# A change to a kernel

A Trainium2 kernel in Tile for eight cores. Each change is traced through the code before it is run; then its result is given, and at the end why.

## The inputs

From the reference program:

~~~python
kernel_name = 'mk_flamingo_gated_d1_seqx_r4_1e1a6c'
~~~

The reference program's inputs, by name, type and shape, before any split over the cores:

~~~text
x: bfloat16 [8, 256, 512]
ctx_2048: bfloat16 [8, 256, 512]
g_xattn: bfloat16 [1]
g_ffn: bfloat16 [1]
L0_xattn_theta_w: bfloat16 [128, 256]
L0_xattn_theta_b: bfloat16 [128]
L0_xattn_phi_w: bfloat16 [128, 256]
L0_xattn_phi_b: bfloat16 [128]
L0_xattn_g_w: bfloat16 [128, 256]
L0_xattn_g_b: bfloat16 [128]
L0_xattn_ln_gamma: bfloat16 [128, 512]
L0_xattn_ln_beta: bfloat16 [128, 512]
L0_xattn_out_w: bfloat16 [256, 128]
L0_xattn_out_b: bfloat16 [256]
L0_ffn_w1: bfloat16 [2048, 512]
L0_ffn_w2: bfloat16 [2048, 512]
L0_ffn_w3: bfloat16 [512, 2048]
~~~

## The kernel

This version passes the check below.

~~~python
from concourse import mybir
from concourse import bass
from concourse.kernels.custom_comms.operand import get_peer_info
from concourse.libnrt import ArmIdentity
from concourse.masks import make_identity
A = mybir.AluOpType
F = mybir.ActivationFunctionType
X = mybir.AxisListType.X
XY = mybir.AxisListType.XY
ET = mybir.EngineType
bf = mybir.dt.bfloat16
f32 = mybir.dt.float32
f16 = mybir.dt.float16
u16 = mybir.dt.uint16
MAGIC = 1536.0
WMAGIC = 192.0
ARMS = 512
PA = {(arm.node_id_4, arm.logical): arm.pa for arm in (ArmIdentity(k, n=ARMS) for k in range(ARMS))}
CORES = ("core_a", "core_b", "hbm")
FLOOR_X = 1e-5 * (1e-5 * 1e-6) ** 0.5
FLOOR_H = 1e-5 * 1e-6**0.5
def input_shard_spec():
    return {
        "x": (CORES, None, None),
        "ctx_2048": (CORES, None, None),
        "L0_ffn_w1": (CORES, None),
        "L0_ffn_w2": (CORES, None),
        "L0_ffn_w3": (None, CORES),
    }
def kernel(tc, ins, outs):
    nc = tc.nc
    G = [list(range(8))]
    ins = {k: v[tuple(slice(None) for _ in v.shape)] for k, v in ins.items()}
    with (
        tc.sbuf_pool(name="sb", bufs=1) as sb,
        tc.psum_pool(name="ps", bufs=8) as ps,
        tc.manual_schedule(engines={ET.PE, ET.DVE, ET.Activation, ET.Pool, ET.SP}),
    ):
        bf_tile = lambda shape, name: sb.tile(shape, bf, name=name)
        wall = sb.tile([128, 8, 6], f32, name="wall")
        WR = [bf_tile([128, 8, 512], f"WR{i}") for i in range(4)] + [bf_tile([128, 8, 2, 512], "WR4")]
        Y = bf_tile([128, 2, 8, 512], "Y")
        loads = load(nc, ins, sb)
        with tc.collective(replica_groups=G, shared_outs=[wall[:], *(w[:] for w in WR), Y[:]], sems=12) as cc:
            body(tc, nc, cc, ins, outs[0][:, :, :], sb, ps, wall, WR, Y, loads)
def load(nc, ins, sb):
    V, S, P, T, D = nc.vector, nc.scalar, nc.gpsimd, nc.tensor, nc.sync
    x = ins["x"][0]
    ctx = ins["ctx_2048"][0]
    def st(shape, dt, name):
        return sb.tile(shape, dt, name=name)
    w1n = st([128, 2, 512], bf, "w1n")
    w2n = [st([128, 512], bf, f"w2n{i}") for i in range(2)]
    w3n = st([128, 4, 256], bf, "w3n")
    xt = st([128, 2, 512], bf, "xt")
    ct = st([128, 2, 512], bf, "ct")
    wth = st([128, 256], bf, "wth")
    wph = st([128, 256], bf, "wph")
    wg = st([128, 256], bf, "wg")
    wo = st([128, 2, 128], bf, "wo")
    gam = st([128, 512], bf, "gam")
    bet = st([128, 512], bf, "bet")
    thb = st([128, 1], bf, "thb")
    phb = st([128, 1], bf, "phb")
    gb = st([1, 128], bf, "gb")
    ob = st([128, 2], bf, "ob")
    gts = st([128, 2], bf, "gts")
    xv = x.rearrange("(a p) t -> p a t", p=128)
    idb = st([128, 128], bf, "idb")
    D.dma_start(out=xt[:, 0], in_=xv[:, 0])
    S.dma_start(out=xt[:, 1], in_=xv[:, 1])
    D.dma_start(out=wph[:], in_=ins["L0_xattn_phi_w"])
    S.dma_start(out=wth[:], in_=ins["L0_xattn_theta_w"])
    D.dma_start(out=wg[:], in_=ins["L0_xattn_g_w"])
    D.dma_start(out=ct[:], in_=ctx.rearrange("(a p) t -> p a t", p=128))
    make_identity(nc, idb[:])
    P.dma_start(out=gb[:], in_=ins["L0_xattn_g_b"].unsqueeze(0))
    P.dma_start(out=thb[:], in_=ins["L0_xattn_theta_b"].unsqueeze(1))
    P.dma_start(out=phb[:], in_=ins["L0_xattn_phi_b"].unsqueeze(1))
    D.dma_start(out=w1n[:], in_=ins["L0_ffn_w1"].rearrange("(a p) t -> p a t", p=128))
    D.dma_start(out=w3n[:], in_=ins["L0_ffn_w3"].rearrange("(a p) t -> p a t", p=128))
    for i in range(2):
        D.dma_start(out=w2n[i][:], in_=ins["L0_ffn_w2"][i * 128 : (i + 1) * 128])
    D.dma_start(out=wo[:], in_=ins["L0_xattn_out_w"].rearrange("(a p) t -> p a t", p=128))
    D.dma_start(out=bet[:], in_=ins["L0_xattn_ln_beta"])
    D.dma_start(out=gam[:], in_=ins["L0_xattn_ln_gamma"])
    with nc.allow_non_contiguous_dma(reason="two bias columns"):
        D.dma_start(out=ob[:], in_=ins["L0_xattn_out_b"].rearrange("(a p) -> p a", p=128), allow_slow_non_contiguous=True)
    return w1n, w2n, w3n, xt, ct, wth, wph, wg, wo, gam, bet, thb, phb, gb, ob, gts, idb
def body(tc, nc, cc, ins, out, sb, ps, wall, WR, Y, loads):
    V, S, P, T, D = nc.vector, nc.scalar, nc.gpsimd, nc.tensor, nc.sync
    w1n, w2n, w3n, xt, ct, wth, wph, wg, wo, gam, bet, thb, phb, gb, ob, gts, idb = loads
    def st(shape, dt, name):
        return sb.tile(shape, dt, name=name)
    def bank(shape=(128, 512), dt=f32, name="bank"):
        return ps.tile(list(shape), dt, name=name, tag="bank")
    P.dma_start(out=gts[:, 0:1], in_=ins["g_xattn"].partition_broadcast(128))
    P.dma_start(out=gts[:, 1:2], in_=ins["g_ffn"].partition_broadcast(128))
    idh = st([128, 128], f16, "idh")
    onesb = st([128, 128], bf, "onesb")
    onesf = st([128, 128], f32, "onesf")
    onesm = st([128, 128], f32, "onesm")
    zb = st([128, 512], bf, "zb")
    mhalf = st([128, 4], f32, "mhalf")
    magic = st([128, 2], f32, "magic")
    epsv = st([128, 2], f32, "epsv")
    wabs = st([128, 6], f32, "wabs")
    gx = st([128, 4, 132], f16, "gx")
    V.memset(zb[:], 0.0)
    V.memset(onesb[:], 1.0)
    V.memset(onesf[:], 1.0)
    V.memset(onesm[:], 1.0 / (128 * 512))
    V.memset(mhalf[:], -0.5)
    V.memset(magic[:, 0:1], -MAGIC)
    V.memset(magic[:, 1:2], -WMAGIC)
    V.memset(wabs[:], 0.0)
    V.memset(gx[:, :, 128:132], 1.0)
    V.memset(epsv[:, 0:1], 0.0)
    V.memset(epsv[:, 1:2], 1e-5)
    V.tensor_copy(idh[:], idb[:])
    tg = st([128, 2], f32, "tg")
    dums = st([128, 1], f32, "dums")
    S.activation(dums[:], epsv[:, 0:1], F.Sqrt)
    def warm(p_, n):
        for _ in range(n):
            T.matmul(p_, lhsT=zb[:, 0:128], rhs=zb[:], start=True, stop=True)
    wTp = st([128, 2, 128], f16, "wTp")
    wTg = st([128, 2, 128], f16, "wTg")
    wTt = st([128, 2, 128], bf, "wTt")
    woT = st([128, 2, 128], f16, "woT")
    pth = bank(name="pth")
    warm(pth[:], 6)
    pTp = bank((128, 2, 128), bf, "pTp")
    for a in range(2):
        T.transpose(pTp[:, a, :], wph[:, a * 128 : (a + 1) * 128], idb[:])
    pT1 = bank((128, 2, 128), bf, "pT1")
    for a in range(2):
        T.transpose(pT1[:, a, :], wth[:, a * 128 : (a + 1) * 128], idb[:])
    warm(pth[:], 1)
    pTg = bank((128, 2, 128), bf, "pTg")
    for a in range(2):
        T.transpose(pTg[:, a, :], wg[:, a * 128 : (a + 1) * 128], idb[:])
    bs = st([128, 2, 6], f32, "bs")
    mv = st([128, 2, 2], f32, "mv")
    mu = st([128, 2], bf, "mu")
    nmu = st([128, 2], f32, "nmu")
    sd = st([128, 2], f32, "sd")
    rs = st([128, 2], f32, "rs")
    xc = st([128, 2, 512], f16, "xc")
    bph = st([128, 1], f32, "bph")
    aw = st([128, 3, 1024], bf, "aw")
    junk2 = st([128, 1024], bf, "junk2")
    csum = st([128, 2], f32, "csum")
    V.bn_stats(bs[:, 0, :], xt[:, 0, :])
    V.bn_stats(bs[:, 1, :], xt[:, 1, :])
    V.bn_aggr(mv[:, 0, :], bs[:, 0, :])
    V.bn_aggr(mv[:, 1, :], bs[:, 1, :])
    S.activation(sd[:], mv[:, :, 1], F.Sqrt, bias=epsv[:, 1:2])
    S.activation(dums[:], magic[:, 0:1], F.Exp)
    V.tensor_scalar(nmu[:], mv[:, :, 0], -1.0, None, op0=A.mult)
    for a in range(2):
        P.tensor_scalar(xc[:, a, :], xt[:, a, :], nmu[:, a : a + 1], 1.0, op0=A.add, op1=A.mult)
    V.tensor_copy(wTt[:], pT1[:])
    V.tensor_copy(mu[:], nmu[:])
    V.reciprocal(rs[:], sd[:])
    for a in range(2):
        V.tensor_scalar(wTp[:, a], pTp[:, a], rs[:, a : a + 1], None, op0=A.mult)
    for a in range(2):
        T.matmul(pth[:], lhsT=wTt[:, a, :], rhs=ct[:, a, :], start=a == 0, stop=a == 1)
    phi = [st([128, 256], f16, f"phi{i}") for i in range(2)]
    the = [st([128, 256], f16, f"the{i}") for i in range(2)]
    pmu = bank((128, 1), f32, "pmu")
    for a in range(2):
        T.matmul(pmu[:], lhsT=wTp[:, a], rhs=mu[:, a : a + 1], start=a == 0, stop=a == 1)
    pph = [bank((128, 256), f32, "pph") for _ in range(2)]
    for i in range(2):
        for a in range(2):
            T.matmul(pph[i][:], lhsT=wTp[:, a], rhs=xt[:, a, i * 256 : (i + 1) * 256], start=a == 0, stop=a == 1)
    for a in range(2):
        V.tensor_scalar(wTg[:, a], pTg[:, a], rs[:, a : a + 1], None, op0=A.mult)
    V.tensor_tensor(bph[:], phb[:], pmu[:], op=A.add)
    S.activation(the[0][:], pth[:, 0:256], F.Identity, bias=thb[:])
    pgx = bank((128, 4, 128), f32, "pgx")
    T.matmul(pgx[:], lhsT=onesb[0:1, :], rhs=gb[:].unsqueeze(1).to_broadcast([1, 4, 128]), start=True, stop=False, skip_group_check=True)
    def gmm(ss):
        for s in ss:
            for a in range(2):
                T.matmul(pgx[:, s, :], lhsT=xc[:, a, s * 128 : (s + 1) * 128], rhs=wTg[:, a],
                         start=False, stop=a == 1, skip_group_check=True)
    gmm((0, 1))
    pws = bank((128, 3), f32, "pws")
    wflat = {i: w[:].rearrange("p a t -> p (a t)") for i, w in ((0, w1n), (2, w3n))}
    def wabs1(i):
        V.tensor_scalar(aw[:, i, :].bitcast(u16), wflat[i].bitcast(u16), 0x7FFF, None, op0=A.bitwise_and)
    def wabs2(i):
        for c in range(8):
            T.matmul(pws[:, i : i + 1], lhsT=aw[:, i, c * 128 : (c + 1) * 128], rhs=onesb[:, 0:1],
                     start=i == 0 and c == 0, stop=c == 7, skip_group_check=True)
    V.tensor_scalar(phi[0][:], pph[0][:], bph[:], None, op0=A.add)
    S.activation(phi[1][:], pph[1][:], F.Identity, bias=bph[:])
    S.activation(the[1][:], pth[:, 256:512], F.Identity, bias=thb[:])
    wabs1(0)
    wabs1(2)
    nmx = st([128, 4], f32, "nmx")
    dg = st([128, 4, 128], bf, "dg")
    E = st([128, 4, 4, 128], f16, "E")
    rden = st([128, 4], f32, "rden")
    txT = st([128, 4, 128], f16, "txT")
    sqs = [st([128, 128], f16, f"sq{b}") for b in range(4)]
    Ssum = st([128, 5, 2], f32, "Ssum")
    V.memset(Ssum[:, 4, 0:1], 0.0)
    V.memset(Ssum[:, 4, 1:2], 512 * 1e-5)
    psc, pst, ptt = {}, {}, {}
    def scores(b):
        psc[b] = bank(name="psc")
        for i in range(2):
            T.matmul(psc[b][:, i * 256 : (i + 1) * 256], lhsT=the[b // 2][:, b % 2 * 128 : b % 2 * 128 + 128], rhs=phi[i][:],
                     start=i == 0, stop=True, skip_group_check=True)
    def scoresT(b):
        pst[b] = bank((128, 4, 128), f32, "pst")
        for s in range(4):
            T.matmul(pst[b][:, s, :], lhsT=phi[s // 2][:, s % 2 * 128 : s % 2 * 128 + 128],
                     rhs=the[b // 2][:, b % 2 * 128 : b % 2 * 128 + 128],
                     start=s == 0, stop=False, skip_group_check=True)
    def rowmax(b):
        V.tensor_reduce(nmx[:, b : b + 1], psc[b][:], axis=X, op=A.max, negate=True)
    def diag(b, E_=P):
        E_.tensor_scalar(dg[:, b, :], idb[:], nmx[:, b : b + 1], 1.0, op0=A.mult, op1=A.mult)
    def expo(b):
        T.matmul(pst[b][:], lhsT=onesb[:], rhs=dg[:, b, :].unsqueeze(1).to_broadcast([128, 4, 128]),
                 start=False, stop=True, skip_group_check=True)
        S.activation(E[:, b, :, :], pst[b][:], F.Exp)
    def values(b):
        ptt[b] = bank((128, 129), f32, "ptt")
        for s in range(4):
            T.matmul(ptt[b][:], lhsT=E[:, b, s, :], rhs=gx[:, s, 0:129], start=s == 0, stop=s == 3)
    def norm(b):
        S.activation(txT[:, b, :], ptt[b][:, 0:128], F.Copy, scale=rden[:, b : b + 1], accum_out=Ssum[:, b, 0:1])
    def vnorm(b):
        V.tensor_scalar(txT[:, b, :], ptt[b][:, 0:128], rden[:, b : b + 1], None, op0=A.mult, op1=A.add, accum_out=Ssum[:, b, 0:1])
    def flip(b):
        T.matmul(ptx[:, b * 128 : (b + 1) * 128], lhsT=txT[:, b, :], rhs=idh[:], start=True, stop=True, skip_group_check=True)
    def sstats(b):
        S.activation(sqs[b][:], txT[:, b, :], F.Square, accum_out=Ssum[:, b, 1:2])
    def stats(b):
        V.scalar_tensor_tensor(sqs[b][:], txT[:, b, :], 1.0, txT[:, b, :], op0=A.mult, op1=A.mult, accum_out=Ssum[:, b, 1:2])
    wsc = st([128, 3], f32, "wsc")
    wmean = st([128, 3], f32, "wmean")
    wq = [st([128, 2, 512], bf, f"wq{i}") for i in range(3)]
    wt3 = st([128, 2, 512], bf, "wt3")
    wt = [[st([128, 512], bf, f"wt{i}{j}")[:] for j in range(2)] for i in range(2)] + [[wt3[:, 0], wt3[:, 1]]]
    pwq = {}
    wsrc = [[(w1n[:, i], 0), (w2n[i][:], 1)] for i in range(2)]
    w3v = w3n[:].rearrange("p a t -> p (a t)").rearrange("p (h f) -> p h f", h=2)
    wsrc.append([(w3v[:, 0], 2), (w3v[:, 1], 2)])
    def ternary(E_, i, js=(0, 1)):
        for j in js:
            w, c = wsrc[i][j]
            E_.tensor_scalar(wq[i][:, j], w, wsc[:, c : c + 1], WMAGIC, op0=A.mult, op1=A.add)
    def wflip(i, js=(0, 1)):
        for j in js:
            pwq[i, j] = bank((128, 512), bf, "pwq")
            for k in range(4):
                if i < 2:
                    w = wq[i][:, j, k * 128 : (k + 1) * 128]
                else:
                    w = wq[i][:].rearrange("p h f -> p (h f)")[:, k * 256 + j * 128 : k * 256 + j * 128 + 128]
                T.transpose(pwq[i, j][:, k * 128 : (k + 1) * 128], w, idb[:])
    def wevac(i, j):
        S.activation(wt[i][j], pwq[i, j][:], F.Sign, bias=magic[:, 1:2])
    def send(out, in_, k, acquire):
        inc = cc.remote_dma_broadcast_einops(out, in_, remote_sem=cc.sems[k], repeat="R p f -> S p R f")
        cc.wait_inc(cc.sems[k], inc, acquire=[acquire])
    def wsend(i):
        if i < 4:
            send(WR[i][:], wt[i // 2][i % 2], 1 + i, WR[i][:])
        else:
            send(WR[4][:].rearrange("p r a t -> p r (a t)"), wt3[:].rearrange("p a t -> p (a t)"), 5, WR[4][:])
    nbet = st([128, 512], bf, "nbet")
    nbs = st([128, 1], f16, "nbs")
    tgI = st([128, 128], f16, "tgI")
    cm = st([128, 2], f32, "cm")
    scores(0)
    rowmax(0)
    scores(1)
    rowmax(1)
    scoresT(0)
    for i in range(2):
        S.activation(junk2[:, 0:512], w2n[i][:], F.Abs, accum_out=wabs[:, 2 + i : 3 + i])
    wabs2(0)
    wabs2(2)
    S.activation(wabs[:, 0:5:4], pws[:, 0:3:2], F.Copy)
    diag(0)
    send(wall[:], wabs[:], 0, wall[:])
    diag(1)
    scores(2)
    rowmax(2)
    scores(3)
    rowmax(3)
    diag(2)
    diag(3, V)
    gmm((2, 3))
    S.activation(gx[:, :, 0:128], pgx[:], F.Copy)
    scoresT(1)
    expo(0)
    bank(name="spare")
    scoresT(2)
    expo(1)
    scoresT(3)
    expo(2)
    expo(3)
    S.activation(tg[:], gts[:], F.Tanh)
    for a in range(2):
        V.tensor_scalar(junk2[:, 512:1024], ct[:, a, :], 1.0, None, op0=A.mult, op1=A.add, accum_out=csum[:, a : a + 1])
    pwm = bank((128, 48), f32, "pwm")
    T.matmul(pwm[:], lhsT=onesf[:], rhs=wall[:].rearrange("p r f -> p (r f)"), start=True, stop=True)
    for b in range(4):
        values(b)
    V.tensor_reduce(wmean[:], pwm[:].rearrange("p (r f h) -> p f r h", f=3, h=2), axis=XY, op=A.add)
    V.tensor_scalar(wmean[:], wmean[:], 1.0 / (2048 * 512), 1e-5, op0=A.mult, op1=A.max)
    V.reciprocal(rden[:, 0:1], ptt[0][:, 128:129])
    V.reciprocal(wsc[:], wmean[:])
    V.reciprocal(rden[:, 1:2], ptt[1][:, 128:129])
    ternary(V, 0, (0,))
    ternary(P, 0, (1,))
    ternary(P, 1, (0,))
    vnorm(0)
    V.reciprocal(rden[:, 2:3], ptt[2][:, 128:129])
    norm(1)
    sstats(1)
    vnorm(2)
    V.reciprocal(rden[:, 3:4], ptt[3][:, 128:129])
    sstats(0)
    wflip(0, (0,))
    wevac(0, 0)
    wsend(0)
    vnorm(3)
    stats(2)
    stats(3)
    pwo = bank((128, 2, 128), bf, "pwo")
    for a in range(2):
        T.transpose(pwo[:, a, :], wo[:, a, :], idb[:])
    wflip(0, (1,))
    S.activation(woT[:], pwo[:], F.Copy, scale=tg[:, 0:1])
    with nc.allow_low_precision(reason="a row sum that only enters a mean"):
        S.activation(nbet[:], bet[:], F.Copy, scale=-1.0, accum_out=nbs[:])
    wevac(0, 1)
    V.tensor_scalar(tgI[:], idb[:], tg[:, 0:1], None, op0=A.mult)
    S.activation(dums[:], magic[:, 0:1], F.Silu)
    ptx = bank(name="ptx")
    for b in range(4):
        flip(b)
    pw = [(bank((128, 256), f32, "pw0a"), 0, 0, 256), (bank((128, 256), f32, "pw0b"), 0, 256, 512), (bank(name="pw1"), 1, 0, 512)]
    for p_, a, i, j in pw[:2]:
        T.matmul(p_[:], lhsT=idb[:], rhs=xt[:, a, i:j], start=True, stop=False)
    pln = bank((128, 10), f32, "pln")
    T.matmul(pln[:], lhsT=onesm[:], rhs=Ssum[:].rearrange("p b f -> p (b f)"), start=True, stop=True)
    pc = bank((128, 2), f32, "pc")
    for a in range(2):
        T.matmul(pc[:, a : a + 1], lhsT=woT[:, a, :], rhs=nbs[:], start=True, stop=True, skip_group_check=True)
    T.matmul(pw[2][0][:], lhsT=idb[:], rhs=xt[:, 1, :], start=True, stop=False)
    tob = st([128, 2], f32, "tob")
    tgn = st([128, 1], f32, "tgn")
    V.tensor_scalar(tgn[:], tg[:, 0:1], 1.0 / 512, None, op0=A.mult)
    ln = st([128, 4], f32, "ln")
    z = st([128, 512], f32, "z")
    h1 = st([128, 512], f16, "h1")
    hs = st([128, 1], f16, "hs")
    pcs = st([128, 2], f32, "pcs")
    V.tensor_reduce(ln[:, 0:2], pln[:].rearrange("p (b f) -> p f b", f=2), axis=X, op=A.add)
    V.scalar_tensor_tensor(ln[:, 2:3], ln[:, 0:1], ln[:, 0:1], ln[:, 1:2], op0=A.mult, op1=A.subtract, reverse1=True)
    P.tensor_tensor(ln[:, 3:4], ln[:, 2:3], mhalf[:, 0:1], op=A.pow)
    wsend(1)
    ternary(P, 1, (1,))
    ternary(P, 2)
    V.scalar_tensor_tensor(z[:], ptx[:], ln[:, 0:1], gam[:], op0=A.subtract, op1=A.mult)
    V.scalar_tensor_tensor(pcs[:], pc[:], 1.0 / 512, mv[:, :, 0], op0=A.mult, op1=A.subtract)
    for p_, a, i, j in pw:
        T.matmul(p_[:], lhsT=woT[:, a, :], rhs=bet[:, i:j], start=False, stop=False)
    for p_, a, i, j in pw:
        T.matmul(p_[:], lhsT=tgI[:], rhs=ct[:, a, i:j], start=False, stop=False)
    pc2 = bank((128, 2), f32, "pc2")
    with nc.allow_low_precision(reason="a row sum that only enters a mean"):
        V.scalar_tensor_tensor(h1[:], z[:], ln[:, 3:4], nbet[:], op0=A.mult, op1=A.max, accum_out=hs[:])
    V.scalar_tensor_tensor(cm[:], csum[:], tgn[:], pcs[:], op0=A.mult, op1=A.subtract, reverse1=True)
    for a in range(2):
        T.matmul(pc2[:, a : a + 1], lhsT=woT[:, a, :], rhs=hs[:], start=True, stop=True, skip_group_check=True)
    for p_, a, i, j in pw:
        T.matmul(p_[:], lhsT=woT[:, a, :], rhs=h1[:, i:j], start=False, stop=True)
    wflip(1)
    wflip(2)
    nm = st([128, 2], f32, "nm")
    x1 = st([128, 2, 512], f32, "x1")
    xs = st([128, 2, 4], f32, "xs")
    xm = [st([128, 260], f32, "xm0a"), st([128, 256], f32, "xm0b"), st([128, 512], f32, "xm1")]
    P.memset(xm[0][:, 256:260], FLOOR_X)
    q1 = st([128, 2, 512], f16, "q1")
    q1T = st([128, 2, 4, 128], bf, "q1T")
    dq = st([128, 2, 4], f32, "dq")
    sab = st([128, 2, 2], f32, "sab")
    V.scalar_tensor_tensor(nm[:], pc2[:], -1.0 / 512, cm[:], op0=A.mult, op1=A.add)
    S.activation(xm[0][:, 0:256], pw[0][0][:], F.Identity, bias=nm[:, 0:1])
    S.activation(xm[1][:], pw[1][0][:], F.Identity, bias=nm[:, 0:1])
    S.activation(xm[2][:], pw[2][0][:], F.Identity, bias=nm[:, 1:2])
    for i in range(2):
        S.activation(junk2[:, 0:256], xm[i][:, 0:256], F.Square, accum_out=xs[:, 0, i : i + 1])
    for i in range(2):
        wevac(1, i)
    S.activation(junk2[:, 0:512], xm[2][:], F.Square, accum_out=xs[:, 1, 0:1])
    def xquant1(a):
        if a:
            V.tensor_reduce(xs[:, 1, 2:3], xm[2][:], axis=X, op=A.max, apply_absolute_value=True)
            V.tensor_scalar(dq[:, 1, 0:1], xs[:, 1, 2:3], FLOOR_X, 1.0 / 127, op0=A.max, op1=A.mult)
        else:
            V.tensor_reduce(xs[:, 0, 2:3], xm[0][:, 0:257], axis=X, op=A.max, apply_absolute_value=True)
            V.tensor_reduce(xs[:, 0, 3:4], xm[1][:], axis=X, op=A.max, apply_absolute_value=True)
            V.tensor_scalar(dq[:, 0, 0:1], xs[:, 0, 2:3], xs[:, 0, 3:4], 1.0 / 127, op0=A.max, op1=A.mult)
    def xquant2(a, n):
        V.reciprocal(dq[:, a, 1:2], dq[:, a, 0:1])
        for c in range(0, 512, n):
            x_, i = (xm[2], c) if a else (xm[c // 256], c % 256)
            V.tensor_scalar(q1[:, a, c : c + n], x_[:, i : i + n], dq[:, a, 1:2], MAGIC, op0=A.mult, op1=A.add)
    KV = (1.0 + 1e-6) / 512
    def xscale1(a):
        if a:
            V.tensor_scalar(dq[:, 1, 2:3], xs[:, 1, 0:1], 1e-11 / KV, None, op0=A.add)
        else:
            V.tensor_scalar(dq[:, 0, 2:3], xs[:, 0, 0:1], xs[:, 0, 1:2], 1e-11 / KV, op0=A.add, op1=A.add)
        P.tensor_tensor(dq[:, a, 2:3], dq[:, a, 2:3], mhalf[:, 0:1], op=A.pow)
    def xscale2(a):
        V.tensor_scalar(dq[:, a, 3:4], dq[:, a, 2:3], dq[:, a, 0:1], KV**-0.5, op0=A.mult, op1=A.mult)
    def xscale3(a):
        V.tensor_scalar(sab[:, a, :], wmean[:, 0:2], dq[:, a, 3:4], None, op0=A.mult)
    def xflip(a, n):
        for i in range(0, 4, n):
            pq = bank((128, n, 128), f16, "pq")
            for k in range(n):
                T.transpose(pq[:, k, :], q1[:, a, (i + k) * 128 : (i + k + 1) * 128], idh[:])
            V.tensor_scalar_add(q1T[:, a, i : i + n, :], pq[:], -MAGIC)
    xquant1(0)
    xquant2(0, 128)
    xflip(0, 1)
    xscale1(0)
    xquant1(1)
    xscale2(0)
    xquant2(1, 256)
    xscale3(0)
    xscale1(1)
    for i in range(2):
        wsend(2 + i)
    for i in range(2):
        wevac(2, i)
    wsend(4)
    V.tensor_copy(tob[:], ob[:])
    V.scalar_tensor_tensor(tob[:], tob[:], tg[:, 0:1], nm[:], op0=A.mult, op1=A.subtract)
    for x_, (_, a, i, j) in zip(xm, pw):
        P.tensor_scalar(x1[:, a, i:j], x_[:, 0 : j - i], tob[:, a : a + 1], 1.0, op0=A.add, op1=A.mult)
    h = st([128, 2, 2048], bf, "h")
    sl = st([128, 4, 512], f32, "sl")
    hst = st([128, 2, 8], f32, "hst")
    hsc = st([128, 2, 8], f32, "hsc")
    hq = st([128, 2, 2048], f16, "hq")
    hT = st([128, 2, 16, 128], bf, "hT")
    pab, ph, slj = {}, {}, {}
    def upmm(a, j, i):
        pab[a, j, i] = bank(name="pab")
        rr = slice(4 * (j % 2), 4 * (j % 2) + 4)
        for k in range(4):
            T.matmul(pab[a, j, i][:].rearrange("p (r f) -> p r f", r=4), lhsT=q1T[:, a, k, :],
                     rhs=WR[2 * (j // 2) + i][:, rr, k * 128 : (k + 1) * 128], start=k == 0, stop=k == 3)
    def silu(a, j):
        slj[a, j] = sl[:, len(slj) % 4, :]
        S.activation(slj[a, j], pab[a, j, 0][:], F.Silu, scale=sab[:, a, 0:1])
    def gate(a, j):
        hj = h[:, a, j * 512 : (j + 1) * 512]
        V.scalar_tensor_tensor(hj, pab[a, j, 1][:], sab[:, a, 1:2], slj[a, j], op0=A.mult, op1=A.mult)
        V.tensor_reduce(hst[:, a, 4 + j : 5 + j], hj, axis=X, op=A.max, apply_absolute_value=True)
    def square(a, j):
        S.activation(junk2[:, 0:512], h[:, a, j * 512 : (j + 1) * 512], F.Square, accum_out=hst[:, a, j : j + 1])
    def up2(a, js):
        for i in range(2):
            for j in js:
                upmm(a, j, i)
                if i == 0:
                    silu(a, j)
                else:
                    gate(a, j)
                    square(a, j)
    def hscale(a):
        V.tensor_reduce(hsc[:, a, 1:2], hst[:, a, 4:8], axis=X, op=A.max)
        V.tensor_scalar(hsc[:, a, 3:4], hsc[:, a, 1:2], FLOOR_H, 1.0 / 127, op0=A.max, op1=A.mult)
        V.reciprocal(hsc[:, a, 4:5], hsc[:, a, 3:4])
    def hquant(a, j, E_=V):
        js = slice(j * 512, (j + 1) * 512)
        E_.tensor_scalar(hq[:, a, js], h[:, a, js], hsc[:, a, 4:5], MAGIC, op0=A.mult, op1=A.add)
    def hflip(a, g):
        ph[g] = bank((128, 4, 128), f16, "ph")
        for i in range(4):
            c = g * 4 + i
            T.transpose(ph[g][:, i, :], hq[:, a, c * 128 : (c + 1) * 128], idh[:])
    def hevac(a, g, E_):
        if E_ is S:
            S.activation(hT[:, a, 4 * g : 4 * g + 4, :], ph[g][:], F.Identity, bias=magic[:, 0:1])
        else:
            V.tensor_scalar_add(hT[:, a, 4 * g : 4 * g + 4, :], ph[g][:], -MAGIC)
    def oscale1(a):
        V.tensor_reduce(hsc[:, a, 0:1], hst[:, a, 0:4], axis=X, op=A.add)
        V.tensor_scalar(hsc[:, a, 2:3], hsc[:, a, 0:1], 1.0 / 2048, 1e-6, op0=A.mult, op1=A.add)
        P.tensor_tensor(hsc[:, a, 2:3], hsc[:, a, 2:3], mhalf[:, 0:1], op=A.pow)
    def oscale2(a):
        V.tensor_scalar(hsc[:, a, 5:6], hsc[:, a, 2:3], hsc[:, a, 3:4], wmean[:, 2:3], op0=A.mult, op1=A.mult)
        V.tensor_scalar(hsc[:, a, 6:7], hsc[:, a, 5:6], tg[:, 1:2], None, op0=A.mult)
    def down(po, a, cs, cols=slice(0, 512)):
        for c in cs:
            j, r = c // 4, c % 4
            T.matmul(po[:], lhsT=hT[:, a, c, :], rhs=WR[4][:, 4 * (j % 2) + r, j // 2, cols], start=c == 0, stop=c == 15)
    for j in (0, 1):
        upmm(0, j, 0)
        silu(0, j)
    upmm(0, 0, 1)
    xflip(1, 2)
    xscale2(1)
    xscale3(1)
    gate(0, 0)
    upmm(0, 1, 1)
    gate(0, 1)
    square(0, 0)
    square(0, 1)
    up2(1, (0, 1))
    up2(0, (2, 3))
    hscale(0)
    hquant(0, 0)
    hquant(0, 1)
    hquant(0, 2)
    hquant(0, 3, P)
    oscale1(0)
    for j in (2, 3):
        upmm(1, j, 0)
        silu(1, j)
    upmm(1, 2, 1)
    hflip(0, 0)
    hflip(0, 1)
    hevac(0, 0, S)
    hevac(0, 1, S)
    gate(1, 2)
    upmm(1, 3, 1)
    hflip(0, 2)
    hflip(0, 3)
    hevac(0, 2, S)
    hevac(0, 3, V)
    gate(1, 3)
    oscale2(0)
    hscale(1)
    for j in range(4):
        hquant(1, j)
    square(1, 2)
    square(1, 3)
    ytmp = st([128, 256], f32, "ytmp")
    ov = out.rearrange("b (a p) t -> p a b t", p=128)
    halves = (slice(0, 256), slice(256, 512))
    pieces = [(a, cols) for a in range(2) for cols in halves]
    def gather(i):
        a, cols = pieces[i]
        ets = (ET.SP,) if i < 3 else (ET.SP, ET.Activation)
        for arm in tc.SwitchCoreId([ET.Pool, *ets], n=ARMS):
            rank = arm.logical % 8
            chip = [PA[arm.node_id_4, arm.logical - rank + r] for r in range(8)]
            if rank:
                to = get_peer_info(arm.pa, chip[0])
                k = 6 + i + (0 if i < 3 else (rank >= 4) + (rank == 7))
                cc.remote_dma(Y[:, a, rank, cols], Y[:, a, 0, cols], remote_sem=cc.sems[k], pid=to.peer_pid,
                              routing_id=to.peer_routing_id, dma_engine_mask=to.peer_dma_mask)
            else:
                if i == 3:
                    groups = ((1, 4, D), (4, 7, S), (7, 8, D))
                else:
                    groups = ((1, 8, D),)
                cc.wait_entry_barrier(synchronizes=[Y[:, a, 1:8, cols]])
                for k, (lo, hi, E_) in enumerate(groups):
                    inc = sum(get_peer_info(src, chip[0]).peer_dma_mask.bit_count() for src in chip[lo:hi])
                    cc.wait_inc(cc.sems[6 + i + k], inc, acquire=[Y[:, a, lo:hi, cols]])
                    rows = slice(lo if i >= 2 else 0, hi)
                    E_.dma_start(out=ov[:, a, rows, cols], in_=Y[:, a, rows, cols])
    pcols = [cols for _, cols in pieces[:3]] + [slice(256, 384), slice(384, 512)]
    po = [bank((128, cols.stop - cols.start), f32, "po") for cols in pcols]
    def yout(i):
        a, cols = i // 2 if i < 4 else 1, pcols[i]
        V.scalar_tensor_tensor(Y[:, a, 0, cols], po[i][:], hsc[:, a, 6:7], x1[:, a, cols], op0=A.mult, op1=A.add)
    down(po[0], 0, range(16), halves[0])
    S.activation(ytmp[:], po[0][:], F.Copy, scale=hsc[:, 0, 6:7])
    P.tensor_tensor(Y[:, 0, 0, halves[0]], ytmp[:], x1[:, 0, halves[0]], op=A.add)
    gather(0)
    down(po[1], 0, range(0, 12), halves[1])
    hflip(1, 0)
    hevac(1, 0, S)
    down(po[1], 0, range(12, 14), halves[1])
    hflip(1, 1)
    hevac(1, 1, V)
    down(po[1], 0, range(14, 16), halves[1])
    hflip(1, 2)
    hevac(1, 2, S)
    hflip(1, 3)
    yout(1)
    hevac(1, 3, V)
    oscale1(1)
    gather(1)
    oscale2(1)
    for i in (2, 3, 4):
        down(po[i], 1, range(16), pcols[i])
        yout(i)
        if i != 3:
            a, cols = pieces[min(i, 3)]
            S.dma_start(out=ov[:, a, 0:1, cols], in_=Y[:, a, 0:1, cols])
            gather(min(i, 3))
~~~

## The check

Each version is built for the chip and then run in the instruction-level simulator with its race detector on. The run must end, and the outputs must be finite and agree with the reference within bounds. A version can fail by a data race, a semaphore race, a deadlock, NaN or inf, wrong values, a read of memory that it has not written, or a refusal by the build. The simulator fills memory that was never written with NaN and refuses most reads of bytes that still belong to an earlier tile. Tile gives a tile its slot at its first write; tiles of one tag take their slots in the order in which the code first writes them, while other ready work may be reordered; a deadlock over slots is found when the kernel is built.

## Change 1, to the kernel above

~~~diff
--- before.py
+++ after.py
@@ -323,29 +323,28 @@
     V.reciprocal(rden[:, 1:2], ptt[1][:, 128:129])
     ternary(V, 0, (0,))
     ternary(P, 0, (1,))
-    ternary(P, 1, (0,))
-    vnorm(0)
-    V.reciprocal(rden[:, 2:3], ptt[2][:, 128:129])
+    norm(0)
     norm(1)
+    for b in (2, 3):
+        V.reciprocal(rden[:, b : b + 1], ptt[b][:, 128:129])
+    for b in (2, 3):
+        vnorm(b)
+    sstats(0)
     sstats(1)
-    vnorm(2)
-    V.reciprocal(rden[:, 3:4], ptt[3][:, 128:129])
-    sstats(0)
     wflip(0, (0,))
     wevac(0, 0)
-    wsend(0)
-    vnorm(3)
     stats(2)
     stats(3)
     pwo = bank((128, 2, 128), bf, "pwo")
     for a in range(2):
         T.transpose(pwo[:, a, :], wo[:, a, :], idb[:])
     wflip(0, (1,))
-    S.activation(woT[:], pwo[:], F.Copy, scale=tg[:, 0:1])
+    P.tensor_scalar(tgI[:], idb[:], tg[:, 0:1], 1.0, op0=A.mult, op1=A.mult)
+    wsend(0)
     with nc.allow_low_precision(reason="a row sum that only enters a mean"):
         S.activation(nbet[:], bet[:], F.Copy, scale=-1.0, accum_out=nbs[:])
     wevac(0, 1)
-    V.tensor_scalar(tgI[:], idb[:], tg[:, 0:1], None, op0=A.mult)
+    V.tensor_scalar(woT[:], pwo[:], tg[:, 0:1], None, op0=A.mult)
     S.activation(dums[:], magic[:, 0:1], F.Silu)
     ptx = bank(name="ptx")
     for b in range(4):
@@ -371,8 +370,7 @@
     V.scalar_tensor_tensor(ln[:, 2:3], ln[:, 0:1], ln[:, 0:1], ln[:, 1:2], op0=A.mult, op1=A.subtract, reverse1=True)
     P.tensor_tensor(ln[:, 3:4], ln[:, 2:3], mhalf[:, 0:1], op=A.pow)
     wsend(1)
-    ternary(P, 1, (1,))
-    ternary(P, 2)
+    ternary(P, 1)
     V.scalar_tensor_tensor(z[:], ptx[:], ln[:, 0:1], gam[:], op0=A.subtract, op1=A.mult)
     V.scalar_tensor_tensor(pcs[:], pc[:], 1.0 / 512, mv[:, :, 0], op0=A.mult, op1=A.subtract)
     for p_, a, i, j in pw:
@@ -399,6 +397,7 @@
     dq = st([128, 2, 4], f32, "dq")
     sab = st([128, 2, 2], f32, "sab")
     V.scalar_tensor_tensor(nm[:], pc2[:], -1.0 / 512, cm[:], op0=A.mult, op1=A.add)
+    ternary(V, 2)
     S.activation(xm[0][:, 0:256], pw[0][0][:], F.Identity, bias=nm[:, 0:1])
     S.activation(xm[1][:], pw[1][0][:], F.Identity, bias=nm[:, 0:1])
     S.activation(xm[2][:], pw[2][0][:], F.Identity, bias=nm[:, 1:2])
~~~

### Trace

1. The diff hunk by hunk.
   - Hunk 1a: `ternary(P, 1, (0,))` leaves its early place. `vnorm(0)` becomes `norm(0)`. The reciprocals for b = 2, 3 are grouped before `vnorm(2)` and `vnorm(3)`. `sstats(0)` now precedes `sstats(1)`. Tiles touched: rden, txT, Ssum, sqs, wq[1].
   - Hunk 1b: `wsend(0)` moves down past `wflip(0, (1,))`. tgI moves from Vector to Pool, and woT moves from Scalar to Vector.
   - Hunk 2: after `wsend(1)`, `ternary(P, 1, (1,))` and `ternary(P, 2)` become `ternary(P, 1)`.
   - Hunk 3: `ternary(V, 2)` is added after the write of nm.
   - No pool tag, shape or semaphore index changes.

2. Is `norm(0)` legal and fed? It reads `ptt[0][:, 0:128]` from PSUM on Scalar and takes `rden[:, 0:1]` as its scale. That value comes from `V.reciprocal(rden[:, 0:1], ptt[0][:, 128:129])`, which stays above it. It writes `txT[:, 0, :]` in f16 and `Ssum[:, 0, 0:1]` in f32, the same bytes `vnorm(0)` wrote. The PSUM page lets ScalarE read PSUM. `sstats(0)` follows on the same engine and reads txT block 0 after its producer in trace order. Nothing fails here.

3. Do the grouped reciprocals feed their users? For b = 2 and then b = 3, rden columns 2 and 3 are written from ptt[2] and ptt[3]. Then `vnorm(2)` and `vnorm(3)` run, and further down `stats(2)` and `stats(3)` read txT blocks 2 and 3. Ssum gets column 0 of rows 0 to 3 from norm(0), norm(1), vnorm(2), vnorm(3), and column 1 from sstats(0), sstats(1), stats(2), stats(3). All eight entries are written before pln's matmul reads Ssum, and row 4 is set by the two memsets.

4. Does tgI on Pool touch PSUM? `P.tensor_scalar(tgI[:], idb[:], tg[:, 0:1], 1.0, ...)` has idb, tg and tgI in SBUF only. The scalar pointer tg is f32, written by `S.activation(tg[:], gts[:], F.Tanh)` far earlier. The multiplication by 1.0 leaves the value unchanged. The reader is the matmul `lhsT=tgI[:], rhs=ct[:, a, i:j]`, traced later. The operand rule holds.

5. Is woT on Vector legal? `V.tensor_scalar(woT[:], pwo[:], tg[:, 0:1], None, op0=A.mult)` has one PSUM tensor input in bf16 and an SBUF f16 output. pwo is `bank((128, 2, 128), bf)`, and woT is [128, 2, 128], so the shapes agree. The PSUM page allows a VectorE read of any dtype. The first reader of woT is pc's matmul, traced after it. Both transposes into pwo precede the read. One line writes woT in full, so no part is missing.

6. Does the later reader of pwo hold up a bank? Counting first writes of tag "bank" from pwq[0,0] as 0: pwo 1, pwq[0,1] 2, ptx 3, pw0a 4, pw0b 5, pln 6, pc 7, pw1 8, pc2 9. With 8 slots, the bank of pwo could be wanted again around pc2. woT stands on Vector before `tgn`, ln and z, all of which precede pc2. The woT write itself needs only pwo and tg. No cycle arises from this move.

7. Does `wsend(0)` still find its data? It sends `wt[0][0]`, written by `wevac(0, 0)`, which still stands above it. `wsend(1)` sends `wt[0][1]`, written by `wevac(0, 1)`, also above. Semaphores 1 and 2 keep their pairing, and the order of sends 0, 1, 2, 3, 4 is kept.

8. wq[1] after the moves: `ternary(P, 1)` uses js = (0, 1), so it writes `wq[1][:, 0]` from w1n half 1 with scale column 0 and `wq[1][:, 1]` from w2n[1] with column 1. Both stand after `wsend(1)`. `wflip(1)` comes after the pw matmul loops, so both halves are traced before their transposes. The single call covers what the two separate calls did.

9. wq[2] after the moves: who writes it before its first read? The write was `ternary(P, 2)`, now removed from the spot after `wsend(1)`. The only writer left is `ternary(V, 2)`, added after `V.scalar_tensor_tensor(nm[:], pc2[:], -1.0 / 512, cm[:], ...)`. The reader is `wflip(2)`, whose line the diff leaves alone. Its place is:
   - `T.matmul(p_[:], lhsT=woT[:, a, :], rhs=h1[:, i:j], start=False, stop=True)`
   - `wflip(1)`
   - `wflip(2)`
   - `nm = st([128, 2], f32, "nm")`, then x1, xs, xm, q1, q1T, dq, sab
   - the nm write, then `ternary(V, 2)`.

   So the read is traced first.

10. `wflip(2)` by hand: j = 0, k = 0 takes `wq[2]` flat columns 0 to 127. At j = 0, k = 2 it takes 512 to 639. At j = 1, k = 3 it takes 768 + 128 = 896 to 1023. All eight transposes read wq[2], and all 1024 columns are unwritten at that point. The tile was created by `wq = [st([128, 2, 512], bf, f"wq{i}") for i in range(3)]`, with no memset or DMA into it. Each name is its own tag, so no other tile fills it.

11. Could the dependency tracking turn the order round? Dependencies follow the trace, and the engines are under `tc.manual_schedule`. The transpose precedes the write, so the later Vector write can only be ordered after the read, as a write-after-read edge. No read-after-write edge exists, because no earlier write of wq[2] exists. The transposes therefore read bytes that nothing has written, on every schedule.

12. What would follow: the garbage goes through `wevac(2, i)` into wt3, then `wsend(4)` into WR[4], and every `down` matmul on all cores uses it. NaN in the outputs would be the later symptom. A slot assigned only at the first write makes a read before it even more irregular, and the build could trip there, but the printed lines do not show that it does.

13. Weighing: steps 2 to 8 close. The certain fault is the transposes of wq[2] traced before `ternary(V, 2)` has written a byte. The forecast is a refusal of a read of never-written memory, ahead of any NaN at the outputs. A build-time slot complaint or deadlock is the lesser possibility.

Verdict before the run: it reads memory that it has not written, or goes out of bounds (chance of passing: 2 in 100).

### Result

The version produced NaN or inf.

~~~text
concourse.bass_interp.WorkerFailure: Worker process crashed during simulation: 1 (exit code 1), 2 (exit code 1), 3 (exit code 1), 4 (exit code 1), 5 (exit code 1), 6 (exit code 1), 7 (exit code 1), 8 (exit code 1)
Worker 1 raised bass_rust.NonfiniteError: pwq_476 has 65536 nan elements, 100%
(The other workers' errors are in this exception's `raised`, and on stderr.)
~~~

## Trying a fix

Steps 9 to 11 found it: `wflip(2)` transposes `wq[2]` before `ternary(V, 2)` writes it. The message's `pwq_476`, 65536 NaN elements, is one whole 128 by 512 `pwq` tile. The flip must follow the write; moving it there keeps the ternary on Vector after `nm`.

~~~diff
--- before.py
+++ after.py
@@ -387,5 +387,4 @@
         T.matmul(p_[:], lhsT=woT[:, a, :], rhs=h1[:, i:j], start=False, stop=True)
     wflip(1)
-    wflip(2)
     nm = st([128, 2], f32, "nm")
     x1 = st([128, 2, 512], f32, "x1")
@@ -399,4 +398,5 @@
     V.scalar_tensor_tensor(nm[:], pc2[:], -1.0 / 512, cm[:], op0=A.mult, op1=A.add)
     ternary(V, 2)
+    wflip(2)
     S.activation(xm[0][:, 0:256], pw[0][0][:], F.Identity, bias=nm[:, 0:1])
     S.activation(xm[1][:], pw[1][0][:], F.Identity, bias=nm[:, 0:1])
~~~

All eight transposes of `wq[2]` now follow both halves of its write, and `wevac(2, i)` still follows them. No PE instruction and no bank tile stands between the old and new places, so TensorE order and the order of tag "bank" stay the same. Vector reaches the ternary after `nm`, whose `pc2` matmuls precede the flip, so no cycle forms. The remaining risk is a second fault in the other moves, hidden by the NaN. Chance of passing: 91 in 100.

The patched version passed the check.

The run confirms that the patched version ends with outputs in bounds; it was not run on a chip. The patch cures the fault: the transposes of `wq[2]` now read written values. It keeps every hunk of the change. As in the change, `ternary(V, 2)` stands after the write of `nm` on Vector, so the transposes that need it cannot run before `nm` is written. `ternary(V, 2)` placed above the old `wflip(2)` would order them too (not run). No run tested the change's other hunks one by one.

## Why change 1 failed

The rule comes from how Tile tracks the accesses to a tile: a producer must be traced before its reader. Tile can order a write that is traced later only after the read, never before it. In the first kernel `ternary(P, 2)` stood before `wflip(2)` and gave the transposes their data.

On a chip the run would be harmed too: `wevac(2, i)` would take signs of leftover SBUF bytes into `wt3`, and `wsend(4)` would send them to `WR[4]` for `down`, so the ternary values of the third weight never enter the result; only its mean does, through `wmean[:, 2:3]` in `oscale2`.

The trace in hindsight. Steps 9 and 10 decided it, and both hold, with the recounted columns 512 to 639 and 896 to 1023.

Step 13 is false in its symptom, "a refusal of a read of never-written memory": the read was allowed, and the run stopped on NaN in the tile that the transposes wrote.

The result settles the doubt of steps 12 and 13: the build raised no slot complaint or deadlock, since the run reached simulation. The patched version passed with the moves of steps 2 to 8 in place, which agrees with their findings. No step rested on left-out lines.

To carry over. When a producer is moved to another engine and later in the trace, find every reader of its tile and check that each is still traced after it, as `wflip(2)` was not.
